# A change to a kernel

A Trainium2 kernel in raw Bass. Each change is traced through the code before it is run; then its result is given, and at the end why.

## The inputs

From the reference program:

~~~python
kernel_name = 'mk_xattn_seq_d4_seqx_r8_6295c4'
~~~

The reference program's inputs, by name, type and shape:

~~~text
x: float32 [4, 256, 512]
ctx_4096: float32 [4, 64, 512]
fside_BxSxS_0: float32 [4, 256, 256]
mask_BxS2_ik0: int32 [4, 64]
L0_xattn_lora_B: float32 [8, 512, 64]
L0_xattn_router_W: float32 [8, 512]
L0_xattn_router_b: float32 [8]
L1_xattn_Wq: float32 [512, 512]
L1_xattn_bq: float32 [512]
L1_xattn_Wk: float32 [512, 512]
L1_xattn_bk: float32 [512]
L1_xattn_Wv: float32 [512, 512]
L1_xattn_bv: float32 [512]
L1_xattn_Wo: float32 [512, 512]
L1_xattn_bo: float32 [512]
L1_xattn_ln_g: float32 [512]
L1_xattn_ln_b: float32 [512]
~~~

## The kernel

This version passes the check below. Parts that the changes do not touch are left out, as marked.

~~~python
from contextlib import ExitStack
import concourse.bass as bass
from concourse import mybir
ALU = mybir.AluOpType
ACT = mybir.ActivationFunctionType
F32 = mybir.dt.float32
F32R = mybir.dt.float32r
BF16 = mybir.dt.bfloat16
I32 = mybir.dt.int32
U32 = mybir.dt.uint32
AX_X = mybir.AxisListType.X
P = 128
B, S, H = 4, 256, 512
V = 64
NH, HD = 32, 16
NE, R = 8, 64
KC = H // P
ST = S // P
HC = P // HD
NBLK, LAYERS = 4, 2
TOPK = 8
SLOPE = 0.01
LORA_SCALE = 32.0 / R
QK_SCALE = HD ** -0.5
MASKED = -1e30
TAKEN = -2.0 ** 127
NAN_LIMIT = 1e4
LN_EPS = 1e-5
PART = 2 * HD
STACKED = 3 * PART + 4
SLOTS = 4
SLOT = 1024
def tile_order():
    order = [("square", 0, 0), ("distance", 0, 0), ("distance", 0, 1), ("lora_a", 0, 0), ("router", 0, 0),
             ("keys", 0, 0), ("mixed", 0, 0), ("update", 0, 0), ("values", 0, 0), ("query", 0, 0),
             ("rows", 0, 0), ("adjacency", 0, 0)]
    for b in range(B - 1):
        n = b + 1
        order += [("lora_a", n, 0), ("scores", b, 0), ("scores", b, 1), ("square", n, 0), ("router", n, 0),
                  ("scores", b, 2), ("scores", b, 3), ("mixed", n, 0), ("distance", n, 0), ("shift", b, 0),
                  ("update", n, 0), ("weights", b, 0), ("weights", b, 1)]
        order += [("output", b - 1, 0)] * (b > 0)
        order += [("weights", b, 2), ("distance", n, 1), ("attend", b, 0), ("weights", b, 3), ("query", n, 0),
                  ("attend", b, 1), ("rows", n, 0), ("adjacency", n, 0)]
    b = B - 1
    order += [("scores", b, i) for i in range(4)]
    order += [("wp", 0, 0), ("shift", b, 0), ("wp", 1, 0), ("spread", 0, 0), ("output", b - 1, 0),
              ("weights", b, 0), ("weights", b, 1), ("weights", b, 2), ("attend", b, 0), ("weights", b, 3),
              ("attend", b, 1), ("wp", 2, 0), ("spread", 1, 0), ("output", b, 0), ("spread", 2, 0),
              ("wp", 3, 0), ("spread", 3, 0)]
    return order
def xattn_graph_kernel(nc, xT, ctx, ctxT, mask, maskT, fsideT, lora_BT, router_WT, router_b,
                       WqT, bq_cols, WkT, bk_cols, WvT, bv, WoT, bo, ln_g, ln_b, out):
    order = tile_order()
    use_of = {key: n for n, key in enumerate(order)}
    stack = ExitStack()
    with stack:
        front = ExitStack()
        def sb(name, shape, dt=F32, where=stack):
            return where.enter_context(nc.sbuf_tensor(name, shape, dt))
        def sem(name):
            return stack.enter_context(nc.semaphore(name))
        points = sb("points", [P, B, ST, H])
        adj = sb("adj", [P, B, KC, H], F32R)
        ident = sb("ident", [P, P])
        ident_wide = sb("ident_wide", [P, (2 * KC - 1) * P], BF16)
        ident_h = ident_wide[:, (KC - 1) * P:KC * P]
        def fb(name, shape, dt=F32):
            return sb(name, shape, dt, front)
        def under(*tensors):
            with ExitStack() as early:
                return [sb(name, shape, dt, early) for name, shape, dt in tensors]
# ... lines 73 to 76 left out
        x_in = fb("x_in", [P, KC, S])
        x1 = fb("x1", [P, KC, S])
        x1_hi = fb("x1_hi", [P, KC, S], F32R)
        q_lo, = under(("q_lo", [P, KC, S], F32R))
        x1_lo = fb("x1_lo", [P, KC, S], F32R)
        q_full, = under(("q_full", [P, KC, S], F32))
        scratch, = under(("scratch", [P, KC * S], F32))
# ... lines 84 to 91 left out
        wk, wv = under(("wk", [P, KC, H], F32), ("wv", [P, KC, H], F32))
        k_blk_hi = fb("k_blk_hi", [P, KC, HC, V], F32R)
        k_stack = fb("k_stack", [P, NH // 2, 2, V], F32R)
        sums, = under(("sums", [P, SLOT], F32))
# ... lines 96 to 105 left out
        shiftT = fb("shiftT", [2 * NH, S], F32R)
        shift = fb("shift", [P, ST, NH])
        lg = fb("lg", [P, ST, NE])
        lgs = fb("lgs", [P, ST, NE])
# ... lines 110 to 121 left out
        b_all = fb("b_all", [P, H])
        diag = fb("diag", [P, HC])
        parity = fb("parity", [P, 2])
        rb_all = fb("rb_all", [P, NE])
# ... lines 126 to 152 left out
        psum = [stack.enter_context(nc.psum_tensor(f"slot{k}", [P, SLOT], F32)) for k in range(SLOTS)]
        loads = {}
        def load_sem(name):
            loads[name] = sem(f"load_{name}")
            return loads[name]
# ... lines 158 to 176 left out
        x1_ready = sem("x1_ready")
        x1_hi_ready = sem("x1_hi_ready")
        x1_lo_ready = sem("x1_lo_ready")
        q_ready = sem("q_ready")
        q_hi_ready = sem("q_hi_ready")
# ... lines 182 to 214 left out
        next_k_stacked = sem("next_k_stacked")
        q_stacked = sem("q_stacked")
        shift_stacked = sem("shift_stacked")
        vblk_consts = sem("vblk_consts")
# ... lines 219 to 236 left out
        def slot(key):
            return psum[use_of[key] % SLOTS]
        u_slot = [psum[(len(order) + k) % SLOTS] for k in (0, 1)]
        y_slot = [psum[(len(order) + k) % SLOTS] for k in (2, 3)]
        def wait_full(eng, *key):
            n = use_of[key]
            eng.wait_ge(slot_full[n % SLOTS], n // SLOTS + 1)
# ... lines 244 to 254 left out
        def wait_read(eng, n):
            kind, b, i = order[n]
            done, count = read_by[kind]
            eng.wait_ge(done, count(b, i))
        def full(ins, *key):
            ins.then_inc(slot_full[use_of[key] % SLOTS], 1)
        def loaded(eng, name, count=1):
            eng.wait_ge(loads[name], 16 * count)
        def chain(eng, step):
            count = [0]
            def link(ins):
                count[0] += 1
                ins.then_inc(step, 1)
                eng.wait_ge(step, count[0])
            return link
        bounce = [nc.dram_tensor(f"{name}_bounce", (2 * B, 2, 4, 2 * S), F32, kind="Internal").ap()
                  for name in ("sums", "inv")]
        k_bounce = [nc.dram_tensor(f"k_{part}_bounce", (KC, P, B, V), F32, kind="Internal").ap()
                    for part in ("hi", "lo")]
        def stack_keys(eng, b):
            for part, which in enumerate((0, 1, 0)):
                for a in range(2):
                    row = PART * part + HD * a
                    src = k_bounce[which].rearrange("c (j a d) b v -> b a d (c j) v", a=2, d=HD)[b, a]
                    eng.dma_start(k_stack[row:row + HD, :, a, :].bitcast(F32), src)\
                       .then_inc(next_k_stacked if b else k_stacked, 16)
        def stack_queries(eng, part, q):
            for j in range(HC // 2):
                eng.dma_start(q_stack[PART * part:PART * (part + 1), j::HC // 2, :].bitcast(F32),
                              q[PART * j:PART * (j + 1)].bitcast(F32))\
                   .then_inc(q_stacked, 16)
        block = stack.enter_context(nc.Block())
        @block.sync
        def _(sp):
            def load(dst, src, name):
                sp.dma_start(dst, src).then_inc(loads[name], 16)
            def chunks(w):
                return w.rearrange("(c p) n -> p c n", p=P)
            def load_x(b):
                load(x_in[:], xT.rearrange("(c p) (b s) -> b p c s", p=P, b=B)[b], f"x{b}")
            def load_xyz(b):
                load(xyz[0:V, :], ctx[b], f"xyz{b}")
                load(xyz_n[0:V, :], ctx[b], f"xyz{b}")
# ... lines 298 to 330 left out
            def stack_all_queries(b):
                if b >= 1:
                    wait_full(sp, "weights", b - 1, KC - 1)
                sp.wait_ge(q_hi_ready, b + 1)
                stack_queries(sp, 0, q_hi)
                stack_queries(sp, 1, q_hi)
                sp.wait_ge(q_lo_ready, b + 1)
                stack_queries(sp, 2, q_lo)
# ... lines 339 to 375 left out
        def _(pe):
            def mm(dst, lhsT, rhs, start, stop):
                return pe.matmul(dst, lhsT, rhs, start=start, stop=stop, skip_group_check=True)
            pe.wait_ge(consts, 2)
            def split_product(ps, w_hi, w_lo, y_hi, y_lo):
                for c in range(KC):
                    for step, (w, y) in enumerate(((w_hi, y_hi), (w_lo, y_hi), (w_hi, y_lo))):
                        for k in range(KC):
                            last = mm(ps[:, c * S:(c + 1) * S], w[:, k, c * P:(c + 1) * P], y[:, k, :],
                                      step == 0 and k == 0, step == 2 and k == KC - 1)
                return last
            def output(b, ps):
                pe.wait_ge(att_ready, b + 1)
                loaded(pe, "wo")
                for t in range(ST):
                    for k in range(KC):
                        last = mm(ps[:, t * H:(t + 1) * H], attT[:, k, t * P:(t + 1) * P], wo[:, k, :],
                                  k == 0, k == KC - 1)
                return last
            def wp(ps, n, b, blk):
                pe.wait_ge(p_hi_ready, n + 1)
                pe.wait_ge(p_lo_ready, n + 1)
                for m in range(KC):
                    dst = ps[:, m * S:(m + 1) * S]
                    for step, (pp, ww) in enumerate(((p_hi, fs_hi), (p_lo, fs_hi), (p_hi, fs_lo))):
                        for k in range(ST):
                            last = mm(dst, pp[:, b, k * H + m * P:k * H + (m + 1) * P], ww[:, blk, k, :],
                                      step == 0 and k == 0, step == 2 and k == ST - 1)
                return last
            def spread(ps, n, b):
                for uu, ready in ((u_hi, u_hi_ready), (u_lo, u_lo_ready)):
                    pe.wait_ge(ready, n + 1)
                    for o in range(ST):
                        for m in range(KC):
                            last = mm(ps[:, o * H:(o + 1) * H], uu[:, b % 2, m, o * P:(o + 1) * P],
                                      adj[:, b, m, :], uu is u_hi and m == 0, uu is u_lo and m == KC - 1)
                return last
            for key in order:
# ... lines 414 to 452 left out
                elif kind == "mixed":
                    pe.wait_ge(mix_ready, ST * (b + 1))
                    for c in range(KC):
                        for t in range(ST):
                            src = mix[:, t].rearrange("p n r -> p (n r)")[:, c * P:(c + 1) * P]
                            last = pe.transpose(ps[:, c * S + t * P:c * S + (t + 1) * P], src, ident[:])
                elif kind == "update":
                    pe.wait_ge(mixT_lo_ready, b + 1)
                    pe.wait_ge(loraB_lo_ready, 1)
                    last = split_product(ps, loraB_hi, loraB_lo, mixT_hi, mixT_lo)
                elif kind == "query":
                    pe.wait_ge(x1_lo_ready, b + 1)
                    pe.wait_ge(wq_lo_ready, 1)
                    last = split_product(ps, wq_hi, wq_lo, x1_hi, x1_lo)
                elif kind == "rows":
                    pe.wait_ge(x1_ready, b + 1)
                    for t in range(ST):
                        for k in range(KC):
                            last = pe.transpose(ps[:, t * H + k * P:t * H + (k + 1) * P],
                                                x1[:, k, t * P:(t + 1) * P], ident[:])
                elif kind == "scores":
                    pe.wait_ge(q_hi_ready, b + 1)
                    pe.wait_ge(kblk_ready, KC * (b + 1))
                    t = i // 2
                    for j in range(2):
                        c = 2 * (i % 2) + j
                        last = mm(ps[:, j * H:(j + 1) * H], q_hi[:, c, t * P:(t + 1) * P],
                                  k_blk_hi[:, c].rearrange("p h v -> p (h v)"), True, True)
                elif kind == "shift":
                    pe.wait_ge(shift_ready, 4 * (b + 1))
                    for t in range(ST):
                        last = pe.transpose(ps[0:NH, t * P:(t + 1) * P], shift[:, t, :], ident[:])
                elif kind == "weights":
                    pe.wait_ge(k_stack_ones, 1)
                    pe.wait_ge(k_stacked, 6 * 16)
                    if b >= 1:
                        pe.wait_ge(next_k_stacked, 6 * 16 * b)
                    pe.wait_ge(q_stacked, 3 * (HC // 2) * 16 * (b + 1))
                    pe.wait_ge(shift_stacked, 16 * (b + 1))
                    for j in range(4):
                        pair = 4 * i + j
                        last = mm(ps[:, j * S:(j + 1) * S],
                                  k_stack[0:STACKED, pair].rearrange("p h v -> p (h v)"), q_stack[0:STACKED, pair, :],
                                  True, True)
                elif kind == "attend":
                    pe.wait_ge(vblk_ready, 4 * (b + 1))
                    pe.wait_ge(vblk_consts, 4)
                    for cc in range(2):
                        c = 2 * i + cc
                        pe.wait_ge(prob_ready, 4 * b + c + 1)
                        for g in range(2):
                            for a in range(2):
                                j = 2 * g + a
                                last = mm(ps[:, (2 * cc + g) * S:(2 * cc + g + 1) * S], v_blk[:, 4 * c + j, :],
                                          probT[:, c % 2, j * S:(j + 1) * S], a == 0, a == 1)
                elif kind == "adjacency":
                    pe.wait_ge(near_ready, KC * (b + 1))
                    dst = ps[:].bitcast(BF16)
# ... lines 511 to 516 left out
                elif kind == "wp":
                    pe.wait_ge(fs_lo_ready, 1)
                    last = wp(ps, b, b, 0)
                elif kind == "spread":
                    pe.wait_ge(adj_ready, b + 1)
                    last = spread(ps, b, b)
                full(last, *key)
            def all_batches(n, blk):
                def free_y(n):
                    pe.wait_ge(points_ready, n - 1)
                def wp_batch(b):
                    wp(u_slot[b % 2], n + b, b, blk).then_inc(wp_done, 1)
                def spread_batch(b):
                    free_y(n + b)
                    spread(y_slot[b % 2], n + b, b).then_inc(mix_done, 1)
                wp_batch(0)
                wp_batch(1)
# ... lines 534 to 538 left out
                spread_batch(3)
            for n in range(len(order) - SLOTS, len(order) - 1):
                wait_read(pe, n)
            with pe.Fori(1, NBLK) as blk:
# ... lines 543 to 546 left out
        def _(act):
# ... lines 548 to 553 left out
            def flat(x, pattern="p c n -> p (c n)"):
                return x[:].rearrange(pattern)
            def split_p(n, b):
                act.activation(p_hi[:, b, :], p_full[:, b % 2, :], ACT.Copy).then_inc(p_hi_ready, 1)
            def value_blocks(b):
                if b == 0:
                    act.wait_ge(vblk_consts, 4)
                    act.wait_ge(v_ready, 1)
                else:
                    wait_full(act, "attend", b - 1, 1)
                lo = (b % 2) * V
                src = v_rows[lo:lo + V, b // 2].rearrange("p (j a i d) -> p j a i d", a=2, i=2, d=HD)
                dst = v_blk[:].rearrange("p (j a) n -> p j a n", a=2)
                for a in range(2):
                    for half in range(2):
                        col = 32 * a + HD * half
                        act.activation(dst[half * V:(half + 1) * V, :, a, col:col + HD], src[:, :, a, half],
                                       ACT.Copy)\
                           .then_inc(vblk_ready, 1)
            def split_x1(b):
                if b >= 1:
                    wait_full(act, "query", b - 1, 0)
                act.wait_ge(x1_ready, b + 1)
                act.activation(flat(x1_hi), flat(x1), ACT.Copy).then_inc(x1_hi_ready, 1)
            def deviation(b):
                if b == 0:
                    act.wait_ge(dve_consts, 4)
                act.wait_ge(var_ready, b + 1)
                act.activation(dev[:], mean_var[:, :, 1], ACT.Sqrt, bias=eps[:]).then_inc(dev_ready, 1)
            def keep_u(ps, b):
                act.activation(u_hi[:, b % 2].rearrange("p m o -> p (m o)"), ps[:], ACT.Copy)\
                   .then_inc(u_hi_ready, 1)
            def next_p(n, b):
                act.wait_ge(p_full_ready, n + B + b + 1)
                split_p(n, b)
            def split_first_p(b):
                act.wait_ge(p_full_ready, b + 1)
                split_p(b, b)
            for key in order:
                kind, b, i = key
                ps = slot(key)
                if kind == "lora_a":
                    if b >= 1:
                        wait_full(act, "router", b - 1, 0)
                    wait_full(act, *key)
                    act.activation(low[:], ps[0:R + NE, 0:S], ACT.Copy).then_inc(low_ready, 1)
                elif kind == "keys":
                    loaded(act, "bk")
                    wait_full(act, *key)
                    for c in range(KC):
                        act.activation(k_full[:, c, :], ps[:, c * B * V:(c + 1) * B * V], ACT.Identity,
                                       bias=bk_col[:, c:c + 1]).then_inc(k_ready, 1)
                elif kind == "square":
                    loaded(act, f"xyz{b}", 2)
                    if b >= 1:
                        wait_full(act, "square", b - 1, 0)
                    act.activation(xyz_sq[:], xyz[0:V, :], ACT.Square).then_inc(sq_ready, 1)
                    wait_full(act, *key)
                    act.activation(xyz_n[V:V + 1, :], ps[V:V + 1, 0:H], ACT.Copy).then_inc(norm_ready, 1)
                elif kind == "router":
                    act.wait_ge(lgs_ready, b + 1)
                    act.activation(lge[:], lgs[:], ACT.Exp).then_inc(lge_ready, 1)
                    if b == 0:
                        loaded(act, "loraB")
                        act.activation(flat(loraB_hi), flat(loraB_raw), ACT.Copy).then_inc(loraB_hi_ready, 1)
                elif kind == "mixed":
                    if b >= 1:
                        wait_full(act, "update", b - 1, 0)
                    wait_full(act, *key)
                    act.activation(flat(mixT_hi), ps[:], ACT.Copy).then_inc(mixT_ready, 1)
                elif key == ("update", 0, 0):
                    loaded(act, "wq")
                    act.activation(flat(wq_hi), flat(wq_raw), ACT.Copy).then_inc(wq_hi_ready, 1)
                    act.wait_ge(k_filled, 1)
                    act.activation(flat(kT_hi), flat(k_full), ACT.Copy).then_inc(k_hi_ready, 1)
                    split_x1(0)
                elif kind == "query":
                    if b >= 1:
                        wait_full(act, "weights", b - 1, KC - 1)
                    else:
                        loaded(act, "bq")
                    wait_full(act, *key)
                    for c in range(KC):
                        act.activation(q_full[:, c, :], ps[:, c * S:(c + 1) * S], ACT.Identity,
                                       bias=bq_col[:, c:c + 1]).then_inc(q_ready, 1)
                    act.wait_ge(q_ready, KC * (b + 1))
                    act.activation(flat(q_hi), flat(q_full), ACT.Copy).then_inc(q_hi_ready, 1)
                elif kind == "shift":
                    if b >= 1:
                        wait_full(act, "weights", b - 1, KC - 1)
                    wait_full(act, *key)
                    act.activation(shiftT[0:NH, :], ps[0:NH, 0:S], ACT.Copy).then_inc(shift_hi, 1)
                    value_blocks(b)
                elif kind == "weights":
                    if i == 2:
                        if b + 1 < B:
                            split_x1(b + 1)
                        if b >= 1:
                            deviation(b - 1)
                    if b == 0 and i == 0:
                        act.wait_ge(mask_ready, 1)
                    if 4 * b + i >= 2:
                        bb, ii = divmod(4 * b + i - 2, 4)
                        wait_full(act, "attend", bb, ii // 2)
                    wait_full(act, *key)
                    act.activation(probT[:, i % 2, :], ps[:], ACT.Exp, bias=mask_col[:, b:b + 1],
                                   scale=QK_SCALE).then_inc(prob_ready, 1)
                    if key == ("weights", B - 2, KC - 1):
                        loaded(act, "fs")
                        act.activation(flat(fs_hi, "p k c o -> p (k c o)"), flat(fs_raw, "p k c o -> p (k c o)"),
                                       ACT.Copy).then_inc(fs_hi_ready, 1)
                    if key == ("weights", B - 1, KC - 1):
                        split_first_p(2)
                elif key == ("scores", B - 1, 0):
                    split_first_p(0)
                    split_first_p(1)
                elif kind == "wp":
                    wait_full(act, *key)
                    keep_u(ps, b)
                elif kind == "output" and b == B - 1:
                    deviation(B - 1)
                    split_first_p(B - 1)
                    next_p(0, 0)
                    next_p(0, 1)
                elif kind == "spread" and b >= 2:
                    next_p(0, b)
                elif kind == "attend":
                    if 2 * b + i >= 1:
                        act.wait_ge(sums_stored, 16 * (2 * b + i))
                    if i == 0:
                        wait_full(act, "update", min(b + 1, B - 1), 0)
                        if b >= 1:
                            wait_full(act, "output", b - 1, 0)
                    wait_full(act, *key)
                    act.activation(sums[V:2 * V, :], ps[V:2 * V, :], ACT.Copy).then_inc(att_read, 1)
                    for g in range(2):
                        act.activation(attT[g * V:(g + 1) * V, 2 * i:2 * i + 2, :],
                                       ps[0:V, :].rearrange("p (c g s) -> p c g s", c=2, g=2)[:, :, g], ACT.Copy)\
                           .then_inc(att_read, 1)
                elif kind == "adjacency":
                    wait_full(act, *key)
                    act.activation(adj[:, b].rearrange("p m n -> p (m n)"), ps[:].bitcast(BF16), ACT.Copy)\
                       .then_inc(adj_ready, 1)
            def blocks(n, last=False):
                def keep_next_u(b):
                    act.wait_ge(wp_done, n + b + 1 - B)
                    keep_u(u_slot[b % 2], b)
                keep_next_u(0)
                keep_next_u(1)
                for b in range(B):
                    if not last:
                        next_p(n, b)
                    if b + 2 < B:
                        keep_next_u(b + 2)
# ... lines 708 to 711 left out
        def _(pool):
# ... lines 713 to 720 left out
            link(pool.affine_select(out=diag[:], in_=diag[:], compare_op=ALU.is_ge, fill=0.0, base=0,
                                    pattern=[[-HD, HC]], channel_multiplier=1))
            link(pool.affine_select(out=diag[:], in_=diag[:], compare_op=ALU.is_ge, fill=0.0, base=HD - 1,
                                    pattern=[[HD, HC]], channel_multiplier=-1))
            link(pool.memset(parity[:], 0.0))
            for first in (3 * PART, 3 * PART + 2):
                link(pool.affine_select(out=parity[:], in_=parity[:], compare_op=ALU.not_equal, fill=1.0, base=-first,
                                        pattern=[[-1, 2]], channel_multiplier=1))
            def key_blocks(b):
                if b >= 1:
                    wait_full(pool, "scores", b - 1, 3)
                for c in range(KC):
                    pool.tensor_tensor(k_blk_hi[:, c],
                                       kT_hi[:, c, b * V:(b + 1) * V].bitcast(F32).unsqueeze(1)
                                       .broadcast_to([P, HC, V]),
                                       diag[:].unsqueeze(2).broadcast_to([P, HC, V]), ALU.mult)\
                        .then_inc(kblk_ready, 1)
            def low_part(lo, full, hi, ready):
                pool.tensor_tensor(lo, full, hi.bitcast(F32), ALU.subtract).then_inc(ready, 1)
            def split_p(b):
                low_part(p_lo[:, b, :], p_full[:, b % 2, :], p_hi[:, b, :], p_lo_ready)
            def split_x1(b):
                wait_full(pool, "query", b - 1, 0)
                pool.wait_ge(q_stacked, 3 * (HC // 2) * 16 * b)
                pool.wait_ge(x1_hi_ready, b + 1)
                low_part(x1_lo[:], x1[:], x1_hi[:], x1_lo_ready)
            def gain_and_offset(b):
                loaded(pool, "ln", 2)
                pool.wait_ge(normed, ST * (b + 1))
                pts = points[:, b]
                link(pool.tensor_tensor(pts, pts, g_all[:].unsqueeze(1).broadcast_to([P, ST, H]), ALU.mult))
                pool.tensor_tensor(pts, pts, b_all[:].unsqueeze(1).broadcast_to([P, ST, H]), ALU.add)\
                    .then_inc(ln_ready, 1)
            for key in order:
                kind, b, i = key
                if kind == "keys":
                    pool.wait_ge(loraB_hi_ready, 1)
                    low_part(loraB_lo[:], loraB_raw[:], loraB_hi[:], loraB_lo_ready)
                elif kind == "mixed" and b == 0:
                    pool.wait_ge(loraB_lo_ready, 1)
                    link(pool.memset(v_blk[:], 0.0))
                    ones_of = v_blk[:].rearrange("p (j a) n -> p j a n", a=2)
                    for a in range(2):
                        for half in range(2):
                            col = V + 32 * a + HD * half
                            pool.memset(ones_of[half * V:(half + 1) * V, :, a, col:col + HD], 1.0)\
                                .then_inc(vblk_consts, 1)
                            pool.wait_ge(vblk_consts, 2 * a + half + 1)
                elif kind == "values":
                    pool.wait_ge(wq_hi_ready, 1)
                    low_part(wq_lo[:], wq_raw[:], wq_hi[:], wq_lo_ready)
                    pool.wait_ge(k_hi_ready, 1)
                    low_part(kT_lo[:], k_full[:], kT_hi[:], k_lo_ready)
                    wait_full(pool, *key)
                    pool.memset(k_stack[:].bitcast(F32), 0.0).then_inc(k_stack_zero, 1)
                    key_blocks(0)
                elif kind == "query":
                    pool.wait_ge(q_hi_ready, b + 1)
                    low_part(q_lo[:], q_full[:], q_hi[:], q_lo_ready)
                    if b >= 1:
                        wait_full(pool, "weights", b - 1, KC - 1)
                        stack_keys(pool, b)
                elif kind == "weights":
                    if i == 2 and b + 1 < B:
                        split_x1(b + 1)
                    if i == 2 and 1 <= b < B - 1:
                        gain_and_offset(b - 1)
                    if i == 3 and b + 1 < B:
                        key_blocks(b + 1)
            pool.wait_ge(p_hi_ready, 3)
            split_p(2)
            with pool.Fori(1, NBLK * LAYERS) as it:
                for b in range(B):
                    pool.wait_ge(p_hi_ready, it * B + b + 1)
                    split_p(b)
        @block.vector
        def _(dve):
            link = chain(dve, dve_step)
            dve.memset(half_neg[:, 0:V], 0.0).then_inc(dve_consts, 1)
            dve.memset(half_neg[:, V:V + 1], -0.5).then_inc(dve_consts, 1)
            dve.memset(xyz[V:V + 1, :], 1.0).then_inc(dve_consts, 1)
            dve.memset(eps[:], LN_EPS).then_inc(dve_consts, 1)
            loaded(dve, "mask_col", 2)
            dve.tensor_scalar(mask_col[:], mask_col_i[:], 0.0, MASKED, ALU.is_equal, ALU.mult).then_inc(mask_ready, 1)
            loaded(dve, "ctxT")
            parts = ctx_t[:].rearrange("p k (a r) -> p k a r", r=R)
            a_tmp = scratch[:, 0:KC * 2 * R].rearrange("p (k a r) -> p k a r", k=KC, a=2)
            link(dve.tensor_tensor(a_tmp, parts[:, :, 0:2], parts[:, :, 2:4], ALU.add))
            dve.tensor_tensor(a_router[:, :, 0:R], a_tmp[:, :, 0], a_tmp[:, :, 1], ALU.add).then_inc(a_ready, 1)
            def leaky(b):
                pts = points[:, b].rearrange("p c n -> p (c n)")
                dve.scalar_tensor_tensor(p_full[:, b % 2, :], pts, SLOPE, pts, ALU.mult, ALU.max)\
                   .then_inc(p_full_ready, 1)
            def activate(b):
                dve.wait_ge(ln_ready, b + 1)
                if b >= 2:
                    dve.wait_ge(p_lo_ready, b - 1)
                leaky(b)
            def nearest(b, i):
                for j in range(2):
                    n = 2 * i + j
                    tile = slot(("distance", b, i))[:, j * H:(j + 1) * H]
                    if j == 0:
                        wait_full(dve, "distance", b, i)
                        if i == 0 and b >= 1:
                            wait_full(dve, "adjacency", b - 1, 0)
                    link(dve.max(top8[:, j], tile))
                    link(dve.match_replace(near_of[:, n], top8[:, j], tile, TAKEN))
                    own = ident_wide[:, (KC - 1 - n) * P:(2 * KC - 1 - n) * P]
                    dve.scalar_tensor_tensor(near_of[:, n], near_of[:, n], TAKEN, own, ALU.is_equal, ALU.add)\
                       .then_inc(near_ready, 1)
            def invert(b, i):
                k = 2 * b + i
                dve.wait_ge(sums_loaded, 16 * (k + 1))
                if k >= 1:
                    dve.wait_ge(inv_stored, 16 * k)
                dve.reciprocal(inv_out[:], sums_in[:]).then_inc(inv_ready, 1)
            def divide(b):
                dve.wait_ge(att_read, 6 * (b + 1))
                dve.wait_ge(inv_loaded, 32 * (b + 1) - 16 * (b == B - 1))
                dve.tensor_tensor(attT[:], attT[:], inv_sums[:], ALU.mult).then_inc(att_ready, 1)
            def add_rows(b, ps):
                pts = points[:, b]
                dve.wait_ge(row_ready, b + 1)
                dve.tensor_tensor(pts, pts, ps[:].rearrange("p (t n) -> p t n", t=ST), ALU.add)\
                   .then_inc(sum_ready, 1)
                dve.wait_ge(sum_ready, b + 1)
                for t in range(ST):
                    link(dve.bn_stats(stats[:, t], pts[:, t]))
                link(dve.bn_aggr(mean_var[:, 0], stats[:, 0]))
                dve.bn_aggr(mean_var[:, 1], stats[:, 1]).then_inc(var_ready, 1)
            def normalize(b):
                pts = points[:, b]
                dve.wait_ge(dev_ready, b + 1)
                link(dve.reciprocal(rstd[:], dev[:]))
                for t in range(ST):
                    dve.tensor_scalar(pts[:, t], pts[:, t], mean_var[:, t, 0:1], rstd[:, t:t + 1],
                                      ALU.subtract, ALU.mult).then_inc(normed, 1)
            def keep_u(ps, n, b):
                dve.wait_ge(u_hi_ready, n + 1)
                dve.tensor_tensor(u_lo[:, b % 2].rearrange("p m o -> p (m o)"), ps[:],
                                  u_hi[:, b % 2].rearrange("p m o -> p (m o)").bitcast(F32), ALU.subtract)\
                   .then_inc(u_lo_ready, 1)
            def update_points(ps, b):
                pts = points[:, b].rearrange("p c n -> p (c n)")
                dve.scalar_tensor_tensor(pts, ps[:], 1.0 / (TOPK + 1), pts, ALU.mult, ALU.add)\
                   .then_inc(points_ready, 1)
            def next_p(n, b):
                dve.wait_ge(points_ready, n + b + 1)
                dve.wait_ge(p_lo_ready, n + b + 3)
                leaky(b)
            def center(b):
                loaded(dve, "ln", 2)
                dve.wait_ge(var_ready, b + 1)
                for t in range(ST):
                    dve.scalar_tensor_tensor(points[:, b, t], points[:, b, t], mean_var[:, t, 0:1], g_all[:],
                                             ALU.subtract, ALU.mult).then_inc(normed, 1)
            def scale(b):
                dve.wait_ge(dev_ready, b + 1)
                link(dve.reciprocal(rstd[:], dev[:]))
                dve.wait_ge(normed, ST * (b + 1))
                if b == B - 2:
                    dve.wait_ge(ln_ready, b)
                for t in range(ST):
                    last = dve.scalar_tensor_tensor(points[:, b, t], points[:, b, t], rstd[:, t:t + 1], b_all[:],
                                                    ALU.mult, ALU.add)
                last.then_inc(ln_ready, 1)
            def split_p(b):
                dve.wait_ge(p_hi_ready, b + 1)
                dve.tensor_tensor(p_lo[:, b, :], p_full[:, b % 2, :], p_hi[:, b, :].bitcast(F32), ALU.subtract)\
                   .then_inc(p_lo_ready, 1)
            def fill_masked():
# ... lines 893 to 909 left out
            for key in order:
                kind, b, i = key
                ps = slot(key)
                if (kind, b, i) == ("distance", 0, 0):
                    dve.wait_ge(consts, 2)
                if kind == "values":
                    loaded(dve, "bv")
                    wait_full(dve, *key)
                    dve.tensor_tensor(v_rows[:], ps[:].rearrange("p (j n) -> p j n", j=B // 2),
                                      bv_all[:].unsqueeze(1).broadcast_to([P, B // 2, H]), ALU.add)\
                       .then_inc(v_ready, 1)
                elif kind == "router":
                    loaded(dve, "rb")
                    if b >= 1:
# ... lines 924 to 926 left out
                    def per_row(x):
                        return x.unsqueeze(2).broadcast_to([P, ST, NE])
# ... lines 929 to 931 left out
                    link(dve.tensor_reduce(top, lg[:], AX_X, ALU.max))
                    dve.tensor_tensor(lgs[:], lg[:], per_row(top), ALU.subtract).then_inc(lgs_ready, 1)
                    dve.wait_ge(lge_ready, b + 1)
                    link(dve.tensor_reduce(total, lge[:], AX_X, ALU.add))
                    link(dve.reciprocal(inv, total))
                    link(dve.tensor_tensor(lgw[:], lge[:], per_row(inv), ALU.mult))
                    for t in range(ST):
                        dve.tensor_tensor(mix[:, t], tiles[:, t, 0:R].unsqueeze(1).broadcast_to([P, NE, R]),
                                          lgw[:, t].unsqueeze(2).broadcast_to([P, NE, R]), ALU.mult)\
                           .then_inc(mix_ready, 1)
                elif kind == "distance" and (b == 0 or i == 1):
                    nearest(b, i)
                elif kind == "mixed":
                    dve.wait_ge(mixT_ready, b + 1)
                    if b >= 2:
                        dve.wait_ge(sums_stored, 32 * (b - 1))
                    dve.tensor_tensor(mixT_lo[:].rearrange("p c s -> p (c s)"), ps[:],
                                      mixT_hi[:].rearrange("p c s -> p (c s)").bitcast(F32), ALU.subtract)\
                       .then_inc(mixT_lo_ready, 1)
                elif kind == "update":
                    if b == 0:
                        fill_masked()
                    wait_full(dve, *key)
                    raw = x_in[:].rearrange("p c s -> p (c s)")
                    dve.scalar_tensor_tensor(raw, ps[:], LORA_SCALE, raw, ALU.mult, ALU.add)\
                       .then_inc(raw_ready, 1)
                    dve.wait_ge(raw_ready, b + 1)
                    if b >= 1:
                        wait_full(dve, "rows", b - 1, 0)
                        dve.wait_ge(x1_lo_ready, b)
                    y = x1[:].rearrange("p c s -> p (c s)")
                    link(dve.tensor_scalar(scratch[:], raw, 0.0, NAN_LIMIT, ALU.max, ALU.min))
                    link(dve.tensor_scalar(y, raw, 0.0, -NAN_LIMIT, ALU.min, ALU.max))
                    link(dve.tensor_tensor(y, y, scratch[:], ALU.add))
                    finite = scratch[:].bitcast(U32)
                    link(dve.tensor_scalar(finite, raw, 0.0, 0.0, ALU.mult, ALU.is_equal))
                    dve.copy_predicated(y, finite, raw).then_inc(x1_ready, 1)
                    if b == 0:
                        dve.wait_ge(x1_hi_ready, 1)
                        dve.tensor_tensor(x1_lo[:], x1[:], x1_hi[:].bitcast(F32), ALU.subtract).then_inc(x1_lo_ready, 1)
                        dve.wait_ge(k_stack_zero, 1)
                        for a in range(2):
                            last = dve.tensor_copy(k_stack[3 * PART:STACKED, :, a, :],
                                                   parity[3 * PART:STACKED, a:a + 1].unsqueeze(2)
                                                   .broadcast_to([4, NH // 2, V]))
                        last.then_inc(k_stack_ones, 1)
                elif kind == "rows":
                    if b == 0:
                        loaded(dve, "bo")
                    wait_full(dve, *key)
                    dve.tensor_tensor(points[:, b], ps[:].rearrange("p (t n) -> p t n", t=ST),
                                      bo_all[:].unsqueeze(1).broadcast_to([P, ST, H]), ALU.add)\
                       .then_inc(row_ready, 1)
                elif kind == "scores":
                    if (b, i) == (B - 1, 0):
                        wait_full(dve, "adjacency", B - 1, 0)
                        activate(0)
                        activate(1)
                    if i == 0 and b >= 1:
                        wait_full(dve, "shift", b - 1, 0)
                    wait_full(dve, *key)
                    pairs = shift[:, i // 2].rearrange("p (a j) -> p j a", a=2)[:, HC * (i % 2):HC * (i % 2 + 1)]
                    dve.tensor_reduce(pairs, ps[:].rearrange("p (j a v) -> p j a v", a=2, v=V),
                                      AX_X, ALU.max, negate=True).then_inc(shift_ready, 1)
                elif kind == "shift":
                    dve.wait_ge(shift_hi, b + 1)
                    dve.tensor_tensor(shiftT[NH:2 * NH, :], ps[0:NH, 0:S], shiftT[0:NH, :].bitcast(F32),
                                      ALU.subtract).then_inc(shift_lo, 1)
                    if b + 1 < B:
                        nearest(b + 1, 0)
                        if b >= 1:
                            divide(b - 1)
                elif key == ("attend", B - 1, 1):
                    invert(b, 0)
                    dve.wait_ge(att_ready, B - 1)
                    dve.wait_ge(att_read, 3 * (2 * b + i) + 1)
                    for g in range(2):
                        dve.reciprocal(inv_sums[g * V:(g + 1) * V, 2 * i:2 * i + 2, :],
                                       sums[V:2 * V, :].rearrange("p (c g s) -> p c g s", c=2, g=2)[:, :, g])\
                           .then_inc(last_inv, 1)
                    dve.wait_ge(last_inv, 2)
                    divide(b)
                elif kind == "attend" and i == 1:
                    invert(b, 0)
                elif kind == "output":
                    if b == B - 2:
                        divide(b)
                    wait_full(dve, *key)
                    add_rows(b, ps)
                    if b >= B - 2:
                        center(b)
                    if b == B - 1:
                        scale(b)
                        activate(b)
                        dve.wait_ge(p_lo_ready, 3)
                        split_p(b)
                        next_p(0, 0)
                        next_p(0, 1)
                elif kind == "wp":
                    keep_u(ps, b, b)
                elif kind == "spread":
                    wait_full(dve, *key)
                    update_points(ps, b)
                    if b >= 2:
                        next_p(0, b)
                elif kind == "weights" and i == 2 and b >= 1:
                    if b < B - 1:
                        normalize(b - 1)
                    else:
                        scale(b - 1)
                        activate(b - 1)
                elif key == ("query", B - 1, 0):
                    wait_full(dve, *key)
                    dve.wait_ge(fs_hi_ready, 1)
                    dve.tensor_tensor(fs_lo[:], fs_raw[:], fs_hi[:].bitcast(F32), ALU.subtract).then_inc(fs_lo_ready, 1)
                if key == ("scores", B - 1, 1):
                    dve.wait_ge(q_lo_ready, B)
                    split_p(0)
                if key == ("scores", B - 1, 3):
                    split_p(1)
                if kind == "scores" and i == 3 and b >= 1:
                    invert(b - 1, 1)
            def blocks(n, last=False):
                def keep_next_u(b):
                    keep_u(u_slot[b % 2], n + b, b)
                keep_next_u(0)
                keep_next_u(1)
                for b in range(B):
                    dve.wait_ge(mix_done, n + b + 1 - B)
                    update_points(y_slot[b % 2], b)
                    if not last:
                        next_p(n, b)
                    if b + 2 < B:
                        keep_next_u(b + 2)
            with dve.Fori(1, NBLK * LAYERS - 1) as it:
                blocks(it * B)
            blocks((NBLK * LAYERS - 1) * B, last=True)
def kernel(**inputs):
    import numpy as np
    import concourse.bacc as bacc
    from concourse.bass_utils import run_bass_kernel_spmd
    a = {k: np.asarray(v) for k, v in inputs.items()}
# ... lines 1074 to 1092 left out
    args = [nc.dram_tensor(f"in_{k}", v.shape, mybir.dt.from_np(v.dtype), kind="ExternalInput").ap()
            for k, v in arrays.items()]
    out = nc.dram_tensor("out_points", (B, S, H), F32, kind="ExternalOutput").ap()
# ... lines 1096 to 1099 left out
~~~

## The check

Each version is built for the chip and then run in the instruction-level simulator with its race detector on. The run must end, and the outputs must be finite and agree with the reference within bounds. A version can fail by a data race, a semaphore race, a deadlock, NaN or inf, wrong values, a read of memory that it has not written, or a refusal by the build. The simulator fills memory that was never written with NaN and refuses most reads of bytes that still belong to an earlier tile.

## Change 1, to the kernel above

~~~diff
--- before.py
+++ after.py
@@ -32,18 +32,17 @@
 SLOT = 1024
 def tile_order():
     order = [("square", 0, 0), ("distance", 0, 0), ("distance", 0, 1), ("lora_a", 0, 0), ("router", 0, 0),
-             ("keys", 0, 0), ("mixed", 0, 0), ("update", 0, 0), ("values", 0, 0), ("query", 0, 0),
-             ("rows", 0, 0), ("adjacency", 0, 0)]
+             ("keys", 0, 0), ("mixed", 0, 0), ("update", 0, 0), ("values", 0, 0), ("query", 0, 0)]
     for b in range(B - 1):
         n = b + 1
-        order += [("lora_a", n, 0), ("scores", b, 0), ("scores", b, 1), ("square", n, 0), ("router", n, 0),
-                  ("scores", b, 2), ("scores", b, 3), ("mixed", n, 0), ("distance", n, 0), ("shift", b, 0),
-                  ("update", n, 0), ("weights", b, 0), ("weights", b, 1)]
+        order += [("lora_a", n, 0), ("scores", b, 0), ("square", n, 0), ("router", n, 0), ("scores", b, 1),
+                  ("scores", b, 2), ("scores", b, 3), ("distance", n, 0), ("mixed", n, 0), ("rows", b, 0),
+                  ("adjacency", b, 0), ("shift", b, 0), ("update", n, 0), ("weights", b, 0), ("weights", b, 1)]
         order += [("output", b - 1, 0)] * (b > 0)
         order += [("weights", b, 2), ("distance", n, 1), ("attend", b, 0), ("weights", b, 3), ("query", n, 0),
-                  ("attend", b, 1), ("rows", n, 0), ("adjacency", n, 0)]
+                  ("attend", b, 1)]
     b = B - 1
-    order += [("scores", b, i) for i in range(4)]
+    order += [("rows", b, 0), ("adjacency", b, 0)] + [("scores", b, i) for i in range(4)]
     order += [("wp", 0, 0), ("shift", b, 0), ("wp", 1, 0), ("spread", 0, 0), ("output", b - 1, 0),
               ("weights", b, 0), ("weights", b, 1), ("weights", b, 2), ("attend", b, 0), ("weights", b, 3),
               ("attend", b, 1), ("wp", 2, 0), ("spread", 1, 0), ("output", b, 0), ("spread", 2, 0),
@@ -670,12 +669,14 @@
                 elif kind == "wp":
                     wait_full(act, *key)
                     keep_u(ps, b)
+                    if b == B - 1:
+                        next_p(0, 2)
                 elif kind == "output" and b == B - 1:
                     deviation(B - 1)
                     split_first_p(B - 1)
                     next_p(0, 0)
                     next_p(0, 1)
-                elif kind == "spread" and b >= 2:
+                elif kind == "spread" and b == B - 1:
                     next_p(0, b)
                 elif kind == "attend":
                     if 2 * b + i >= 1:
@@ -1029,10 +1030,12 @@
                         next_p(0, 1)
                 elif kind == "wp":
                     keep_u(ps, b, b)
+                    if b == B - 1:
+                        next_p(0, 2)
                 elif kind == "spread":
                     wait_full(dve, *key)
                     update_points(ps, b)
-                    if b >= 2:
+                    if b == B - 1:
                         next_p(0, b)
                 elif kind == "weights" and i == 2 and b >= 1:
                     if b < B - 1:
~~~

### Trace

**Step 1. The hunks.**
- `tile_order`, prologue: `("rows", 0, 0)` and `("adjacency", 0, 0)` leave it, so it has 10 entries instead of 12.
- `tile_order`, loop: `scores b 1` moves behind `router n`. `distance n 0` and `mixed n` swap. `rows b` and `adjacency b` now stand between `mixed n` and `shift b`, and `rows n`/`adjacency n` leave the end.
- `tile_order`, tail: `rows 3` and `adjacency 3` precede the last scores. All PSUM slot numbers (`use_of[key] % SLOTS`) and `slot_full` counts shift with these.
- Activation queue: `next_p(0, 2)` moves from `spread 2` to after `keep_u` of `wp 3`; it touches `p_full`, `p_hi`, `p_full_ready` and `p_hi_ready`.
- Vector queue: the same move for its `next_p(0, 2)`, touching `points`, `p_full`, `points_ready` and `p_lo_ready`.

**Step 2. The new order by number.**
Prologue: 0 square0, 1 and 2 distance0, 3 lora_a0, 4 router0, 5 keys, 6 mixed0, 7 update0, 8 values, 9 query0.
First trip, b=0: 10 lora_a1, 11 scores00, 12 square1, 13 router1, 14–16 scores01–03, 17 distance(1,0), 18 mixed1, 19 rows0, 20 adjacency0, 21 shift0, 22 update1, 23–25 weights00–02, 26 distance(1,1), 27 attend00, 28 weights03, 29 query1, 30 attend01.
Middle trip, b=1, runs 31–52: 38 distance(2,0), 39 mixed2, 40 rows1, 41 adjacency1, 42 shift1, with output0 at 46.
Last trip, b=2, runs 53–74: 60 distance(3,0), 64 shift2.
Tail: 75 rows3, 76 adjacency3, 77–80 scores3, 81 wp0, 82 shift3, 83 wp1, 84 spread0, 85 output2, 86–91 weights and attend, 92 wp2, 93 spread1, 94 output3, 95 spread2, 96 wp3, 97 spread3.
The total is 98, and the key set is unchanged. So `u_slot` stays at slots 2 and 3 and `y_slot` at 0 and 1.

**Step 3. Does `rows b` still read the right `x1`?**
The tensor engine waits `x1_ready >= b + 1`, then transposes `x1`. The next writer is the vector queue at `update` b+1, behind `wait_full(dve, "rows", b - 1, 0)`, with its b being the new batch. At update1 that is rows0, number 19, which the tensor queue reaches before 22. At update3 it is rows2, also earlier in that order. The right batch is read.

**Step 4. Does `adjacency b` still find its masks, and are they released?**
It waits `near_ready >= KC * (b + 1)`. For b=0 that is 4: `nearest(0,0)` and `nearest(0,1)` give two each at numbers 1 and 2. For b=1 (number 41) it is 8, with `nearest(1,0)` in the vector queue's `shift 0` branch and `nearest(1,1)` at number 26. The overwrite of `near_of` is held by `wait_full(dve, "adjacency", b - 1, 0)`, and adjacency0 at 20 precedes shift0. So the masks themselves are ordered, provided `nearest(1,0)` can run where it is issued.

**Step 5. Where is the distance tile read, and who needs its slot?**
The vector queue's branch is `elif kind == "distance" and (b == 0 or i == 1): nearest(b, i)`. For (1,0) it does nothing. The only call is in the `shift` branch: `dve.wait_ge(shift_hi, b + 1)`, the subtraction into `shiftT`, then `nearest(b + 1, 0)`. So distance(1,0) is read only after shift0 has been produced and copied.
Its slot is 17 % 4 = 1. The slot of shift0 is 21 % 4 = 1. The distance between the two is exactly `SLOTS`.

**Step 6. Was that so before?**
In the old order, the loop ran `mixed n, distance n 0, shift b, update n, weights b 0, weights b 1`. The tile four after distance was `weights b 1`, three behind shift, so the read did not wait on the slot's next tenant. Now `mixed`, `rows` and `adjacency` lie between, making shift itself the next tenant of that slot.

**Step 7. Does the tensor queue wait for the tenant?**
The head of its loop, lines 414–452, is left out. Printed are `wait_read(eng, n)`, which takes `read_by[kind]`, and its use after the order: `for n in range(len(order) - SLOTS, len(order) - 1): wait_read(pe, n)`, the release of the last tenants. No printed wait inside the `shift` branch guards the slot; there is only `shift_ready >= 4 * (b + 1)`. A reuse of slot 1 therefore has two cases.
- With the reuse wait for tile 17, the transposes of shift0 wait for `nearest(1,0)` to finish. That is behind `shift_hi >= 1` on the vector queue. `shift_hi` is raised by the activation queue's copy from `ps[0:NH, 0:S]`, behind `wait_full(act, *key)` for shift0. That full count comes only from the tensor engine's last shift0 transpose, which stands behind the wait. The circle is closed on three queues.
- Without it, shift0 overwrites partitions 0–31, columns 0–255, of a distance tile that is still to be read, which would corrupt `top8` for those rows.
The ring arithmetic and the drain loop point to the first case.

**Step 8. Could another increment of `near_ready` open the circle?**
By shift0, the vector queue has given 4 from batch 0. `distance(1,1)` is number 26 and cannot give its share earlier, since that queue is in program order and stands at `shift_hi`. A count for tile 17 must exceed 4 to mean that the tile was read. Nothing opens it. The middle trip repeats the pattern (38 and 42), as does the last (60 and 64).

**Step 9. The remaining moves.**
Vector, number 96: `keep_u(ps, 3, 3)` waits `u_hi_ready >= 4`, then `next_p(0, 2)` waits `points_ready >= 3`, given by spread0–2 (number 95 precedes it), and `p_lo_ready >= 5`. The five are batches 0–3 and the first split of the pool's loop, which needs `p_hi_ready >= 5` from the activation queue's `next_p(0, 0)` at output3. That one needs only `p_full_ready >= 5`, produced at the vector queue's output3.
Activation, number 96: `keep_u` is issued first, then `next_p(0, 2)` waits `p_full_ready >= 7`; the vector queue needs only the already issued `u_hi` increment. The two queues order the split in the same place, so this part would hold if reached.
The moved `scores b 1` is still read by the vector queue in its turn, with router1 before it on both queues.

**Step 10. Weighing.**
The earliest fault is at shift0, on every schedule: the slot of distance(1,0) is wanted by the very tile whose completion its only reader awaits. The forecast is a hang among the tensor, activation and vector queues. A race or wrong neighbours is the alternative only if the hidden loop head lacks the reuse wait.

Verdict before the run: it deadlocks (chance of passing: 4 in 100).

### Result

The version deadlocked.

~~~text
DeadlockException: Deadlock detected!
simulate(): machine quiescent with 13 timeline(s) still parked — deadlock:
  Core 0: ACT waits for PE, PE waits for DVE, DVE waits for ACT.
  The program has branches, so an instruction said to be still to come may never run.
  Core 0: ACT is stuck at I-2011 (Activation, kernel.py:644): slot_full1 (Sem125) is 5 and must be >= 6. PE I-490 (Matmult, kernel.py:483) would add 1, but comes 2 instructions after I-488, where PE is stuck; 19 more instructions would add to it.
  Core 0: PE is stuck at I-488 (EventSemaphore, just before kernel.py:483): near_ready (Sem183) is 4 and must be >= 6. DVE I-2559 (TensorScalarPtr, kernel.py:831) would add 1, but comes 4 instructions after I-2552
~~~

## Trying a fix

Steps 5 to 8 found it. PE at I-488 wants near_ready 6 before shift0 reuses slot 1; DVE, holding 4, waits for ACT, and ACT for shift0's slot_full1 6. Distance must stop being four before shift; restoring mixed ahead of distance does that in all three trips.

~~~diff
--- before.py
+++ after.py
@@ -37,5 +37,5 @@
         n = b + 1
         order += [("lora_a", n, 0), ("scores", b, 0), ("square", n, 0), ("router", n, 0), ("scores", b, 1),
-                  ("scores", b, 2), ("scores", b, 3), ("distance", n, 0), ("mixed", n, 0), ("rows", b, 0),
+                  ("scores", b, 2), ("scores", b, 3), ("mixed", n, 0), ("distance", n, 0), ("rows", b, 0),
                   ("adjacency", b, 0), ("shift", b, 0), ("update", n, 0), ("weights", b, 0), ("weights", b, 1)]
         order += [("output", b - 1, 0)] * (b > 0)
~~~

Shift0 (21) now follows mixed1 (17), which the vector queue reads beforehand. Distance(1,0) (18) is followed by update1 (22), which may wait for `nearest` because shift0 is already issued. Later trips match, and the total stays 98. The moved rows, adjacency and `next_p` stay. The remaining risk is an ordering in left-out code, such as shared memory or sync-queue waits, that relied on the old places of square or rows. Chance of passing: 86 in 100.

The patched version passed the check.

The run confirms that `mixed n` before `distance n 0` opens the circle in all three trips; the patched version was not run on a chip. The patch cures the fault and adds no wait. It gives up one part of the change, the early place of `distance n 0` ahead of `mixed n`. By the printed code another mend is possible, though no run tested it: in the vector queue's `shift` branch, `nearest(b + 1, 0)` could be issued before the wait on `shift_hi`, since it waits only for `distance n 0` and `adjacency b`, both ahead of `shift b`. The moved `rows`, `adjacency`, `square` and `next_p` passed together.

## Why change 1 failed

The rule is in the code: `psum[use_of[key] % SLOTS]` gives a tile the slot of the tile four places earlier, and the tensor queue must see that tile read. A tile's reader may therefore not wait on the tile four places later. In the first kernel the tile four after `distance n 0` was `weights b 1`, behind `shift b`.

A chip would hang too (not run): the three waits can never be met, which the Trainium skill's page on debugging hangs lists as a cause.

The trace in hindsight. Steps 5 and 7 decided it, and both hold. One sentence is false: step 1 says that all PSUM slot numbers shift, but tiles 0–9 and 77–97, and some between, such as shift0 at 21, keep theirs. That does not touch the verdict. The order numbers, the total of 98, `u_slot` at 2 and 3, and the counts 5 and 7 in step 9 recount correctly.

Step 7 rested on the left-out head of the tensor loop and inferred the reuse wait from the drain loop. The message settles that, so its second case, an overwrite of an unread tile, does not arise. In the patched version slot 1 passes to shift0 from tile 17, now mixed1. Step 9's late part was not reached by the failing run; the patched version ran through it and passed.

To carry over. When a tile order over a ring of PSUM slots is changed, check for each tile that its reader, at the place where its queue really issues it, does not wait on the tile exactly `SLOTS` later or on anything behind it.
